# Earlier x_b/x_c hand-over steps in the vector schedule, and setup zero-fills shared with GpSimd

A Trainium2 kernel in raw Bass, reviewed for correctness before it was run.

## The reference

~~~python
import numpy as np
import jax
import jax.numpy as jnp
def _softmax(x, axis=-1):
    return jax.nn.softmax(x, axis=axis)
def _gelu(x):
    return jax.nn.gelu(x, approximate=True)
def _silu(x):
    return jax.nn.silu(x)
def _sigmoid(x):
    return jax.nn.sigmoid(x)
def _layernorm(x, axis=-1, eps=1e-05):
    m = jnp.mean(x, axis=axis, keepdims=True)
    v = jnp.var(x, axis=axis, keepdims=True)
    return (x - m) / jnp.sqrt(v + eps)
def _scatter_add(tgt, idx, src, axis=0):
    return tgt.at[idx].add(src)
def _segment_sum(src, seg, n):
    return jax.ops.segment_sum(src, seg, n)
kernel_name = 'mk_conv_preact_d2_conv_nhwc256_r2_d50e73'
def setup_inputs(seed: int=0):
    np.random.seed(seed)
    _w = jnp.asarray
    def _rec_inputs():
        import jax
        import jax.numpy as jnp
        _gk = jax.random.key(seed)
        x = -8.268e-05 + 0.9999 * jax.random.normal(jax.random.fold_in(_gk, 1), (32, 56, 56, 128), jnp.float32)
        return x
    x = _rec_inputs()
    def _L0_conv_setup():
        import jax, jax.numpy as jnp
        import numpy as np
        WIN = (7, 7)
        SHIFT = (3, 3)
        HEADS = 8
        def _rel_pos_index(wh, ww):
            ch, cw = np.meshgrid(np.arange(wh), np.arange(ww), indexing='ij')
            coords = np.stack([ch, cw]).reshape(2, -1)
            rel = (coords[:, :, None] - coords[:, None, :]).transpose(1, 2, 0)
            rel[:, :, 0] += wh - 1
            rel[:, :, 1] += ww - 1
            rel[:, :, 0] *= 2 * ww - 1
            return rel.sum(-1)
        def _attn_mask(pad_H, pad_W, ws, ss):
            m = np.zeros((pad_H, pad_W))
            h_slices = ((0, -ws[0]), (-ws[0], -ss[0]), (-ss[0], None))
            w_slices = ((0, -ws[1]), (-ws[1], -ss[1]), (-ss[1], None))
            cnt = 0
            for h in h_slices:
                for w in w_slices:
                    m[h[0]:h[1], w[0]:w[1]] = cnt
                    cnt += 1
            m = m.reshape(pad_H // ws[0], ws[0], pad_W // ws[1], ws[1])
            m = m.transpose(0, 2, 1, 3).reshape(-1, ws[0] * ws[1])
            diff = m[:, None, :] - m[:, :, None]
            return np.where(diff != 0, -100.0, 0.0).astype(np.float32)
        key = jax.random.key(seed)
        ks = jax.random.split(key, 6)
        B, H, W, C = (32, 56, 56, 128)
        return {'x': jax.random.normal(ks[0], (B, H, W, C), jnp.float32), 'qkv_weight': jax.random.normal(ks[1], (3 * C, C), jnp.float32) * 0.02, 'qkv_bias': jax.random.normal(ks[2], (3 * C,), jnp.float32) * 0.02, 'proj_weight': jax.random.normal(ks[3], (C, C), jnp.float32) * 0.02, 'proj_bias': jax.random.normal(ks[4], (C,), jnp.float32) * 0.02, 'rel_pos_table': jax.random.normal(ks[5], ((2 * WIN[0] - 1) * (2 * WIN[1] - 1), HEADS), jnp.float32) * 0.02}
    _L0_conv_all = _L0_conv_setup()
    _L0_conv_in = {k: v for k, v in _L0_conv_all.items() if k in ('qkv_weight', 'qkv_bias', 'proj_weight', 'proj_bias', 'rel_pos_table')}
    del _L0_conv_all
    def _L1_conv_setup():
        import jax, jax.numpy as jnp
        import numpy as np
        K_SIZE = 3
        CH_IN = 128
        NFILT = 128
        def _magnitude_aware_weight(w):
            scale = jax.lax.stop_gradient(jnp.mean(jnp.abs(w), axis=(0, 1, 2), keepdims=True))
            bw_no_grad = scale * jnp.sign(w)
            clipped = jnp.clip(w, -1.0, 1.0)
            return jax.lax.stop_gradient(bw_no_grad) - jax.lax.stop_gradient(clipped) + clipped
        key = jax.random.key(seed)
        k1, k2 = jax.random.split(key)
        x = jax.random.normal(k1, (32, 56, 56, CH_IN), dtype=jnp.float32)
        stdv = 1.0 / np.sqrt(K_SIZE * K_SIZE * CH_IN)
        w = jax.random.normal(k2, (K_SIZE, K_SIZE, CH_IN, NFILT), dtype=jnp.float32) * stdv
        pruning_mask = jnp.ones((K_SIZE * K_SIZE * CH_IN, NFILT), dtype=jnp.float32)
        return {'x': x, 'w': w, 'pruning_mask': pruning_mask}
    _L1_conv_all = _L1_conv_setup()
    _L1_conv_in = {k: v for k, v in _L1_conv_all.items() if k in ('w', 'pruning_mask')}
    del _L1_conv_all
    return {'x': x, 'L0_conv_qkv_weight': _L0_conv_in['qkv_weight'], 'L0_conv_qkv_bias': _L0_conv_in['qkv_bias'], 'L0_conv_proj_weight': _L0_conv_in['proj_weight'], 'L0_conv_proj_bias': _L0_conv_in['proj_bias'], 'L0_conv_rel_pos_table': _L0_conv_in['rel_pos_table'], 'L1_conv_w': _L1_conv_in['w'], 'L1_conv_pruning_mask': _L1_conv_in['pruning_mask']}
def reference(x, L0_conv_qkv_weight, L0_conv_qkv_bias, L0_conv_proj_weight, L0_conv_proj_bias, L0_conv_rel_pos_table, L1_conv_w, L1_conv_pruning_mask):
    import jax
    import jax.numpy as jnp
    def _L0_conv_ref(x, qkv_weight, qkv_bias, proj_weight, proj_bias, rel_pos_table):
        import jax, jax.numpy as jnp
        import numpy as np
        WIN = (7, 7)
        SHIFT = (3, 3)
        HEADS = 8
        def _rel_pos_index(wh, ww):
            ch, cw = np.meshgrid(np.arange(wh), np.arange(ww), indexing='ij')
            coords = np.stack([ch, cw]).reshape(2, -1)
            rel = (coords[:, :, None] - coords[:, None, :]).transpose(1, 2, 0)
            rel[:, :, 0] += wh - 1
            rel[:, :, 1] += ww - 1
            rel[:, :, 0] *= 2 * ww - 1
            return rel.sum(-1)
        def _attn_mask(pad_H, pad_W, ws, ss):
            m = np.zeros((pad_H, pad_W))
            h_slices = ((0, -ws[0]), (-ws[0], -ss[0]), (-ss[0], None))
            w_slices = ((0, -ws[1]), (-ws[1], -ss[1]), (-ss[1], None))
            cnt = 0
            for h in h_slices:
                for w in w_slices:
                    m[h[0]:h[1], w[0]:w[1]] = cnt
                    cnt += 1
            m = m.reshape(pad_H // ws[0], ws[0], pad_W // ws[1], ws[1])
            m = m.transpose(0, 2, 1, 3).reshape(-1, ws[0] * ws[1])
            diff = m[:, None, :] - m[:, :, None]
            return np.where(diff != 0, -100.0, 0.0).astype(np.float32)
        B, H, W, C = x.shape
        ws, ss = (list(WIN), list(SHIFT))
        for i in range(2):
            if (H, W)[i] <= ws[i]:
                ws[i] = (H, W)[i]
                ss[i] = 0
        hd = C // HEADS
        pad_b = (ws[0] - H % ws[0]) % ws[0]
        pad_r = (ws[1] - W % ws[1]) % ws[1]
        x = jnp.pad(x, ((0, 0), (0, pad_b), (0, pad_r), (0, 0)))
        pad_H, pad_W = (H + pad_b, W + pad_r)
        shifted = ss[0] + ss[1] > 0
        if shifted:
            x = jnp.roll(x, (-ss[0], -ss[1]), axis=(1, 2))
        nWh, nWw = (pad_H // ws[0], pad_W // ws[1])
        nW, N = (nWh * nWw, ws[0] * ws[1])
        x = x.reshape(B, nWh, ws[0], nWw, ws[1], C).transpose(0, 1, 3, 2, 4, 5).reshape(B * nW, N, C)
        qkv = x @ qkv_weight.T + qkv_bias
        qkv = qkv.reshape(B * nW, N, 3, HEADS, hd).transpose(2, 0, 3, 1, 4)
        q, k, v = (qkv[0], qkv[1], qkv[2])
        q = q * hd ** (-0.5)
        attn = jnp.einsum('whnd,whmd->whnm', q, k)
        rpb = rel_pos_table[np.asarray(_rel_pos_index(ws[0], ws[1]))]
        attn = attn + jnp.transpose(rpb, (2, 0, 1))[None]
        if shifted:
            mask = jnp.asarray(_attn_mask(pad_H, pad_W, ws, ss))
            attn = attn.reshape(B, nW, HEADS, N, N) + mask[None, :, None]
            attn = attn.reshape(B * nW, HEADS, N, N)
        attn = jax.nn.softmax(attn, axis=-1)
        x = jnp.einsum('whnm,whmd->whnd', attn, v).transpose(0, 2, 1, 3).reshape(B * nW, N, C)
        x = x @ proj_weight.T + proj_bias
        x = x.reshape(B, nWh, nWw, ws[0], ws[1], C).transpose(0, 1, 3, 2, 4, 5).reshape(B, pad_H, pad_W, C)
        if shifted:
            x = jnp.roll(x, (ss[0], ss[1]), axis=(1, 2))
        return x[:, :H, :W, :]
    def _L1_conv_ref(x, w, pruning_mask):
        import jax, jax.numpy as jnp
        import numpy as np
        K_SIZE = 3
        CH_IN = 128
        NFILT = 128
        def _magnitude_aware_weight(w):
            scale = jax.lax.stop_gradient(jnp.mean(jnp.abs(w), axis=(0, 1, 2), keepdims=True))
            bw_no_grad = scale * jnp.sign(w)
            clipped = jnp.clip(w, -1.0, 1.0)
            return jax.lax.stop_gradient(bw_no_grad) - jax.lax.stop_gradient(clipped) + clipped
        kernel = _magnitude_aware_weight(w) * pruning_mask.reshape(K_SIZE, K_SIZE, CH_IN, NFILT)
        out = jax.lax.conv_general_dilated(x, kernel, window_strides=(1, 1), padding='SAME', dimension_numbers=('NHWC', 'HWIO', 'NHWC'))
        return out
    def _gn(v, G=32, eps=1e-05):
        B_, H_, W_, C_ = v.shape
        g = v.reshape(B_, H_, W_, G, C_ // G)
        m = jnp.mean(g, axis=(1, 2, 4), keepdims=True)
        s = jnp.var(g, axis=(1, 2, 4), keepdims=True)
        return ((g - m) / jnp.sqrt(s + eps)).reshape(v.shape)
    def _ln_c(v, eps=1e-06):
        m = jnp.mean(v, axis=-1, keepdims=True)
        s = jnp.var(v, axis=-1, keepdims=True)
        return (v - m) / jnp.sqrt(s + eps)
    def _ln_t(v, eps=1e-05):
        m = jnp.mean(v, axis=-1, keepdims=True)
        s = jnp.var(v, axis=-1, keepdims=True)
        return (v - m) / jnp.sqrt(s + eps)
    def _to_tokens(v):
        B_, H_, W_, C_ = v.shape
        return v.reshape(B_, H_ * W_, C_)
    def _from_tokens(t, like):
        return t.reshape(like.shape)
    x = x + _L0_conv_ref(_gn(x), L0_conv_qkv_weight, L0_conv_qkv_bias, L0_conv_proj_weight, L0_conv_proj_bias, L0_conv_rel_pos_table)
    x = x + _L1_conv_ref(_gn(x), L1_conv_w, L1_conv_pruning_mask)
    return x
_drawn_inputs = setup_inputs
def setup_inputs(seed=0):
    import zlib
    import numpy as np
    out = dict(_drawn_inputs(seed))
    spreads = {}
    factors = {'L0_conv_qkv_weight': 6.827,
     'L0_conv_qkv_bias': 8.0,
     'L0_conv_proj_weight': 6.132,
     'L0_conv_proj_bias': 3.231,
     'L0_conv_rel_pos_table': 8.0}
    for name, (base, spread) in spreads.items():
        noise = np.random.default_rng([zlib.crc32(name.encode()), seed]).standard_normal(out[name].shape)
        drawn = base * np.exp(spread * noise) if base else spread * noise
        out[name] = jnp.asarray(drawn.astype(out[name].dtype))
    for name, factor in factors.items():
        out[name] = (out[name] * factor).astype(out[name].dtype)
    return out
~~~

## The kernel before

This version passed the check below.

Parts that the change does not touch are left out, as marked.

~~~python
from contextlib import ExitStack
import concourse.bass as bass
from concourse import mybir
ALU = mybir.AluOpType
ACT = mybir.ActivationFunctionType
AX = mybir.AxisListType
F32 = mybir.dt.float32
F16 = mybir.dt.float16
I32 = mybir.dt.int32
RMAX = bass.bass_isa.ReduceOp.max
IMGS, H, W, C = 32, 56, 56, 128
WIN, SHIFT, HEADS = 7, 3, 8
N = WIN * WIN
HD = C // HEADS
ROWS = H // WIN
NWIN = W // WIN
WP = NWIN // 2
PAIRS = HEADS // 2
UNITS = ROWS * PAIRS
ODD = 64
QP = ODD + N
RT = WIN * W
VW = 2 * HD + 2
TAPS = 9
PLANES, KW = 4, 3
TILE_ROWS = 8
TILES = H // TILE_ROWS
TP = TILE_ROWS * W
TPAIRS = TILE_ROWS // 2
PP = TPAIRS * W
SUB = 4
SP_ = TP // SUB
PIX = H * W
PAD = W + 2
EPS = 1e-5
TINY = 1e-30
RSQRT_SEED = 0x5F3759DF
NEWTON = 3
WRAP = W - SHIFT
LAG_T, LAG_PV = 2, 3
MID, END = 0, 1
OT_AT, PROJ_AT = 7, 9
XC_AT = {3: (1, 3), 4: (3, 5), 5: (5, 6), 7: (0, 1), 8: (6, 7)}
XB_AT = {5: (1, 3), 6: (3, 6), 8: (0, 1), 10: (6, 7)}
G2_JOBS = ((6, END), (7, MID))
NORM2_AT = 9
VHI_AT, VLO_AT = 10, 12
TIN_JOBS = ((10, END), (11, MID), (12, END), (13, MID), (14, END), (16, END), (18, END))
G1_JOBS = ((20, END), (22, MID))
NORM1_AT, HI_AT, LO_AT = 23, 24, 26
CONV_AT, CONV_STEPS = 12, 4
TOUT_LAG = 1
PLANE_ORDER = (1, 0, 2, 3)
CONV_PARTS = ((0, 3, 5), (3, 3, 4), (3, 3, 4), (4, 4, 0))
STEADY = 2
def live(i, shift=0):
    return not isinstance(i, int) or 0 <= i + shift < IMGS
def need(eng, sem, value):
    if not isinstance(value, int) or value > 0:
        eng.wait_ge(sem, value)
def misc_jobs(i):
    jobs = []
    for r in range(ROWS):
        for first, kind in ((OT_AT, "ot"), (PROJ_AT, "proj")):
            turn, u = divmod(first + PAIRS * r, UNITS)
            if live(i, -turn):
                jobs.append(((u, END), kind, r))
    for k in range(TILES):
        turn, u = tile_turned(k)
        if live(i, -1 - turn):
            jobs.append(((u, MID), "tout", k))
    for shift, kind, places in ((-1, "gn2", G2_JOBS), (1, "tin", TIN_JOBS), (1, "gn1", G1_JOBS)):
        if live(i, shift):
            jobs.extend((place, kind, n) for n, place in enumerate(places))
    return sorted(jobs)
def tile_done(k):
    return divmod(CONV_AT + CONV_STEPS * (k + 1) - 1, UNITS)
def tile_turned(k):
    return divmod(CONV_AT + CONV_STEPS * (k + 1) + TOUT_LAG, UNITS)
def half_done(k):
    return divmod(CONV_AT + CONV_STEPS * (k + 1) - 2, UNITS)
def misc_number(i, kind, index):
    if isinstance(i, int):
        before, order = sum(len(misc_jobs(j)) for j in range(-1, i)), misc_jobs(i)
# ... lines 85 to 96 left out
def build_block(nc, x, wqkv, bqkv, wproj, bproj, table, wconv, prune, ident_d, group_d, parity_d, mask_d, out):
    with ExitStack() as ctx:
        def sb(name, shape, dt=F32):
            return ctx.enter_context(nc.sbuf_tensor(name, shape, dt))
        def pb(name, shape):
            return ctx.enter_context(nc.psum_tensor(name, shape, F32))
        def sem(name):
            return ctx.enter_context(nc.semaphore(name))
        scores_ps = pb("scores_ps", [128, 2, 512])
        probsT_ps = pb("probsT_ps", [128, 512])
        attn_ps = pb("attn_ps", [128, 512])
        conv_ps = pb("conv_ps", [128, PLANES, 256])
        qkv_ps = pb("qkv_ps", [128, 512])
# ... lines 110 to 134 left out
        x_n = sb("x_n", [128, H + 2, W])
        tok_hi = sb("tok_hi", [128, ROWS * NWIN, ODD], F16)
        tok_lo = sb("tok_lo", [128, ROWS * NWIN, ODD], F16)
        plane = sb("plane", [128, 2, PLANES, TPAIRS, W])
        plane_hi = sb("plane_hi", [128, PLANES, H // 2, PAD], F16)
        plane_lo = sb("plane_lo", [128, PLANES, H // 2, PAD], F16)
        m_1, m_sum, m_diff = sb("m_1", [128, PP]), sb("m_sum", [128, PP]), sb("m_diff", [128, PP])
        conv_y = sb("conv_y", [128, TPAIRS, 2, W])
        x_out = sb("x_out", [SP_, TILES * SUB, C])
        q = sb("q", [128, 2, NWIN, N])
        k = sb("k", [128, 2, NWIN, 2, N])
        v = sb("v", [128, 2, NWIN, PAIRS, VW])
        s_sb = sb("s_sb", [128, 4, WP, 2, N])
        s_max = sb("s_max", [128, 4, 2 * WP])
        probs = sb("probs", [128, 2, WP, 2, ODD])
        probsT = sb("probsT", [128, 2, NWIN, N])
        recip = sb("recip", [128, 2, 2 * WP, 2])
        o_sb = sb("o_sb", [128, WP, C])
        oT_hi = sb("oT_hi", [128, WIN, W], F16)
        oT_lo = sb("oT_lo", [128, WIN, W], F16)
        class Norm:
            def __init__(self, name, chunks, uses):
                self.uses = uses
                self.stats = sb(f"{name}_stats", [128, chunks, 6])
                self.mv = sb(f"{name}_mv", [128, 2])
                self.mean = sb(f"{name}_mean", [128, 1])
                self.dev = sb(f"{name}_dev", [128, 1])
                self.var = sb(f"{name}_var", [128, 2])
                self.ve = sb(f"{name}_ve", [128, 1])
                self.half = sb(f"{name}_half", [128, 1])
                self.y = sb(f"{name}_y", [128, 1])
                self.t = sb(f"{name}_t", [128, 1])
                self.shift = sb(f"{name}_shift", [128, 1])
                self.stat = sem(f"{name}_stat")
                self.mv_ready = sem(f"{name}_mv_ready")
                self.var_ready = sem(f"{name}_var_ready")
                self.ready = sem(f"{name}_ready")
                self.ready_steps = sem(f"{name}_steps")
                self.newton = sem(f"{name}_newton")
                self.applied = sem(f"{name}_applied")
        gn1, gn2 = Norm("gn1", TILES, ROWS), Norm("gn2", ROWS + 1, TILES)
        const_in = sem("const_in")
        setup_v = sem("setup_v")
        rel_zeroed = sem("rel_zeroed")
        tap_sums, channel_max, channel_max_all = sem("tap_sums"), sem("channel_max"), sem("channel_max_all")
        qkv_scaled, proj_turned, proj_scaled = sem("qkv_scaled"), sem("proj_turned"), sem("proj_scaled")
        setup_pe = sem("setup_pe")
        setup_pool = sem("setup_pool")
        setup_done = sem("setup_done")
        x_loaded = [sem(f"x_loaded{t}") for t in range(TILES)]
        x_stored = [sem(f"x_stored{t}") for t in range(TILES)]
        misc_ready, misc_free = sem("misc_ready"), sem("misc_free")
        qkv_ready, qkv_free = sem("qkv_ready"), sem("qkv_free")
        dve_held, pool_held = sem("dve_held"), sem("pool_held")
        scores_ready = sem("scores_ready")
        biased = sem("biased")
        max_ready = sem("max_ready")
        sub_ready = sem("sub_ready")
        probs_ready = sem("probs_ready")
        probsT_ready = sem("probsT_ready")
        probsT_sb = sem("probsT_sb")
        attn_ready = sem("attn_ready")
        recip_ready = sem("recip_ready")
        attn_norm = sem("attn_norm")
        oT_hi_ready = sem("oT_hi_ready")
        xa_free = sem("xa_free")
        xc_ready = sem("xc_ready")
        tok_hi_ready, tok_lo_ready = sem("tok_hi_ready"), sem("tok_lo_ready")
        plane_ready = sem("plane_ready")
        plane_hi_ready, plane_lo_ready = sem("plane_hi_ready"), sem("plane_lo_ready")
        conv_half = sem("conv_half")
        conv_ready = sem("conv_ready")
        m1_ready = sem("m1_ready")
        conv_sums = sem("conv_sums")
        conv_out = sem("conv_out")
        x_tiles = x.rearrange("n (t a) w c -> n t (a w) c", t=TILES).rearrange("n t (s p) c -> n t p s c", p=SP_)
        out_tiles = out.rearrange("n (t a) w c -> n t (a w) c", t=TILES).rearrange("n t (s p) c -> n t p s c", p=SP_)
        def flat(t):
            return t[:].rearrange("p a b -> p (a b)")
        wc_raw = flat(x_b)[:, 0:TAPS * C].rearrange("p (t c) -> p t c", c=C)
        wc_mask = flat(x_b)[:, TAPS * C:2 * TAPS * C].rearrange("p (t c) -> p t c", c=C)
        wc_k = flat(x_c)[:, 0:TAPS * C].rearrange("p (t c) -> p t c", c=C)
        wc_clip = flat(x_c)[:, TAPS * C:2 * TAPS * C].rearrange("p (t c) -> p t c", c=C)
        wc_u = flat(x_b)[:, 0:PLANES * KW * C].rearrange("p (t c) -> p t c", c=C)
        wc_sum = flat(x_n)[:, 0:C]
        wc_neg = flat(x_n)[:, C:2 * C]
        wc_absmax = flat(x_n)[:, 2 * C:3 * C]
        wc_chmax = flat(x_n)[:, 3 * C:4 * C]
# ... lines 223 to 234 left out
                body(i)
        @block.sync
        def _(sp):
            loads = [
                (ident[:], ident_d), (group[:], group_d), (parity[:], parity_d),
                (w_in[:, 0:3, :], wqkv.rearrange("(t p) c -> p t c", p=128)), (w_in[:, 3, :], wproj),
                *((b_in[:, t:t + 1], bqkv[t * C:(t + 1) * C].rearrange("(p a) -> p a", a=1)) for t in range(3)),
                (b_in[:, 3:4], bproj.rearrange("(p a) -> p a", a=1)),
                (wc_raw, wconv.rearrange("a b i o -> i (a b) o")),
                (wc_mask, prune.rearrange("(t i) o -> i t o", i=C)),
                (mask, mask_d),
            ]
            for dst, src in loads:
                sp.dma_start(dst, src).then_inc(const_in, 16)
            for t in range(TILES):
                sp.dma_start(x_in[:, t * SUB:(t + 1) * SUB, :], x_tiles[0, t]).then_inc(x_loaded[t], 16)
            sp.wait_ge(rel_zeroed, 1)
            span = 2 * WIN - 1
            for half in range(2):
                for r1 in range(WIN):
                    src = bass.AP(tensor=table.tensor, offset=table.offset + r1 * span * HEADS,
                                  ap=[[HEADS, WIN], [span * HEADS, WIN], [1, WIN * HEADS]])
                    p0 = ODD * half + r1 * WIN
                    sp.dma_start(rel_rev[p0:p0 + WIN].rearrange("p (r c) h -> p r (c h)", c=WIN), src)\
                        .then_inc(const_in, 16)
            def body(i):
                for u in range(UNITS):
                    for kind, t in misc_at(i, u):
                        if kind == "tin" and live(i, 2):
                            sp.wait_ge(misc_ready, misc_number(i, kind, t) + 1)
                            sp.dma_start(x_in[:, t * SUB:(t + 1) * SUB, :], x_tiles[i + 2, t]).then_inc(x_loaded[t], 16)
                        if kind == "tout":
                            img = i - 1 - tile_turned(t)[0]
                            sp.wait_ge(misc_free, misc_number(i, kind, t) + 1)
                            sp.dma_start(out_tiles[img, t], x_out[:, t * SUB:(t + 1) * SUB, :]).then_inc(x_stored[t], 16)
            over_images(sp, body)
            for t in range(TILES):
                sp.wait_ge(x_stored[t], 16 * IMGS)
        @block.gpsimd
        def _(pool):
            pool.wait_ge(channel_max, 1)
            nc.gpsimd.partition_all_reduce(wc_chmax, wc_absmax, 128, RMAX).then_inc(setup_pool, 1)
            def newton(gn, img):
                tt = nc.gpsimd.tensor_tensor
                done = [0]
                def then(ins):
                    done[0] += 1
                    ins.then_inc(gn.newton, 1)
                    pool.wait_ge(gn.newton, img * (4 * NEWTON + 1) + done[0])
                pool.wait_ge(gn.ready_steps, (img + 1) * 3)
                for _ in range(NEWTON):
                    then(tt(gn.t[:], gn.y[:], gn.y[:], ALU.mult))
                    then(tt(gn.t[:], gn.t[:], gn.half[:], ALU.mult))
                    then(tt(gn.t[:], gn.t[:], three_halves[:], ALU.add))
                    then(tt(gn.y[:], gn.t[:], gn.y[:], ALU.mult))
                then(tt(gn.shift[:], gn.mean[:], gn.y[:], ALU.mult))
                tt(gn.shift[:], zero[:], gn.shift[:], ALU.subtract).then_inc(gn.ready, 1)
            pool.wait_ge(setup_done, 1)
            def body(i):
                for u in range(UNITS):
                    if live(i):
                        pool.wait_ge(max_ready, i * UNITS + u + 1)
                        s = s_sb[0:QP, u % 4].rearrange("p w h m -> p (w h) m")
                        top = s_max[0:QP, u % 4].unsqueeze(2).to_broadcast((QP, 2 * WP, N))
                        nc.gpsimd.tensor_tensor(s, s, top, ALU.subtract).then_inc(sub_ready, 1)
                    for gn, jobs, shift in ((gn1, G1_JOBS, 1), (gn2, G2_JOBS, -1)):
                        if u == jobs[1][0] + 1 and live(i, shift):
                            newton(gn, i + shift)
                    t, half = divmod(u - NORM2_AT, 2)
                    if 0 <= t < TILES and live(i, -1):
                        number = (i - 1) * TILES + t
                        if half == 0:
                            if t == 0:
                                pool.wait_ge(gn2.ready, i)
                                pool.wait_ge(xc_ready, i * len(XC_AT))
                                need(pool, plane_ready, (i - 1) * TILES * 2)
                                if live(i):
                                    pool.wait_ge(tok_lo_ready, (i + 1) * ROWS)
                                pool.sem_inc(pool_held, 1)
                            y0, y1 = t * TILE_ROWS + (t > 0), min((t + 1) * TILE_ROWS + 1, H)
                            nc.gpsimd.tensor_scalar(x_n[:, 1 + y0:1 + y1, :], x_c[:, y0:y1, :], gn2.y[:], gn2.shift[:],
                                                    ALU.mult, ALU.add).then_inc(gn2.applied, 1)
                            pool.wait_ge(gn2.applied, number + 1)
# ... lines 318 to 322 left out
                        for j in (2 * half, 2 * half + 1):
                            last = nc.gpsimd.tensor_tensor(plane[:, t % 2, j], *sums[j])
                        last.then_inc(plane_ready, 1)
                    row = u - NORM1_AT
                    if 0 <= row < ROWS and live(i, 1):
# ... lines 328 to 331 left out
                        for rows, cols, y0, x0 in roll_pieces(WIN, row * WIN):
                            n, m = rows.stop - rows.start, cols.stop - cols.start
                            rows = slice(1 + row * WIN + rows.start, 1 + row * WIN + rows.stop)
                            last = nc.gpsimd.tensor_scalar(x_n[:, rows, cols], x_a[:, y0:y0 + n, x0:x0 + m],
                                                           gn1.y[:], gn1.shift[:], ALU.mult, ALU.add)
                        last.then_inc(gn1.applied, 1)
            over_images(pool, body)
        @block.scalar
        def _(act):
            act.wait_ge(setup_done, 1)
            def exp_unit(i, g, slot):
                act.wait_ge(sub_ready, g + 1)
                need(act, probsT_ready, g - 1)
                nc.scalar.activation(probs[0:QP, slot % 2, :, :, 0:N], s_sb[0:QP, slot % 4], ACT.Exp)\
                    .then_inc(probs_ready, 1)
            def evacuate_probsT(i, g, slot):
# ... lines 348 to 351 left out
            def misc(i, u, place):
                for kind, t in misc_at(i, u, (place,)):
# ... lines 354 to 359 left out
                    if kind == "tin":
                        act.wait_ge(misc_ready, number + 1)
                        need(act, xa_free, (i + 1) * len(XB_AT) - (t < TILES - 1))
                        need(act, gn1.applied, (i + 1) * ROWS)
                        nc.scalar.copy(flat(x_a)[:, t * TP:(t + 1) * TP].rearrange("c (s p) -> c s p", s=SUB),
# ... lines 365 to 373 left out
            def body(i):
                for u in range(UNITS):
# ... lines 376 to 394 left out
                        elif j == 1:
                            for e in range(2):
                                last = nc.scalar.activation(k[:, slot, :, e, :], tokens, ACT.Identity,
                                                            bias=k_bias[:, e:e + 1], scale=k_scale[:, e:e + 1])
                        else:
                            parts = ([(0, 4, 0, 0), (0, 4, 1, 1)] if j == 2 else
                                     [(0, 4, 4, 0), (0, 3, 5, 1), (3, 1, 0, 1)])
                            vals = qkv_ps[:].rearrange("p (w a e d) -> p w a e d", w=NWIN // 2, e=2, d=HD)
                            for b, n, w0, e in parts:
                                half = slice(ODD * e, ODD * e + ODD)
                                last = nc.scalar.copy(v[half, slot, w0:w0 + n, :, e * HD:(e + 1) * HD],
                                                      vals[half, b:b + n, :, e, :])
                        last.then_inc(qkv_free, 1)
                    misc(i, u, END)
                    row = u - HI_AT
                    if 0 <= row < ROWS and live(i, 1):
                        act.wait_ge(gn1.applied, (i + 1) * ROWS + row + 1)
                        need(act, qkv_ready, (i * ROWS + row + 1) * 4)
                        nc.scalar.copy(
                            tok_hi[:, row * NWIN:(row + 1) * NWIN, 0:N].rearrange("p w (r c) -> p w r c", c=WIN),
                            x_n[:, 1 + row * WIN:1 + (row + 1) * WIN, :].rearrange("p r (w c) -> p w r c", c=WIN))\
                            .then_inc(tok_hi_ready, 1)
                    t, half = divmod(u - VHI_AT, 2)
                    if 0 <= t < TILES and live(i, -1):
                        act.wait_ge(plane_ready, ((i - 1) * TILES + t) * 2 + half + 1)
                        need(act, conv_ready, (i - 2) * TILES + t + 1)
                        two = slice(2 * half, 2 * half + 2)
                        nc.scalar.copy(plane_hi[:, two, t * TPAIRS:(t + 1) * TPAIRS, 1:W + 1], plane[:, t % 2, two])\
                            .then_inc(plane_hi_ready, 1)
            over_images(act, body)
        @block.vector
        def _(dve):
            done = [0]
            def step(ins):
                done[0] += 1
                ins.then_inc(setup_v, 1)
                dve.wait_ge(setup_v, done[0])
            vec = nc.vector
            step(vec.memset(rel_rev, 0.0))
            dve.sem_inc(rel_zeroed, 1)
            for buf, value in ((tok_hi, 0.0), (tok_lo, 0.0), (plane_hi, 0.0), (plane_lo, 0.0), (v, 0.0), (probs, 0.0),
                               (scores_ps, 0.0), (attn_ps, 1.0)):
                vec.memset(buf[:], value)
            vec.memset(three_halves[:], 1.5)
            vec.memset(zero[:], 0.0)
            step(vec.memset(ones, 1.0))
            for e in range(2):
                step(vec.memset(v[ODD * e:ODD * e + N, :, :, :, 2 * HD + e:2 * HD + e + 1], 1.0))
            dve.wait_ge(const_in, 16 * N_CONST)
            wide = (128, TAPS, C)
            by_tap = "p t c -> p c t"
            step(vec.tensor_reduce(wc_sum, wc_raw.rearrange(by_tap), AX.X, ALU.add, apply_absolute_value=True))
            dve.sem_inc(tap_sums, 1)
            dve.wait_ge(setup_pe, 1)
            step(vec.tensor_scalar(wc_neg, misc_ps[:, 0:C], -1.0 / (TAPS * C), None, ALU.mult))
            step(vec.tensor_scalar(wc_k, wc_raw, 0.0, None, ALU.is_gt))
            step(vec.scalar_tensor_tensor(out=wc_k, in0=wc_raw, scalar=0.0, in1=wc_k, op0=ALU.is_lt, op1=ALU.subtract))
            step(vec.tensor_tensor(wc_k, wc_k, wc_neg.unsqueeze(1).to_broadcast(wide), ALU.mult))
            step(vec.tensor_scalar(wc_clip, wc_raw, -1.0, 1.0, ALU.max, ALU.min))
            step(vec.tensor_tensor(wc_k, wc_k, wc_clip, ALU.subtract))
            step(vec.tensor_tensor(wc_k, wc_k, wc_clip, ALU.add))
            step(vec.tensor_tensor(wc_k, wc_k, wc_mask, ALU.mult))
            step(vec.tensor_reduce(wc_absmax, wc_k.rearrange(by_tap), AX.X, ALU.max, apply_absolute_value=True))
            dve.sem_inc(channel_max, 1)
            dve.wait_ge(setup_pool, 1)
            step(vec.tensor_scalar(wc_chmax, wc_chmax, TINY, None, ALU.max))
            dve.sem_inc(channel_max_all, 1)
            step(vec.reciprocal(wc_inv, wc_chmax))
            step(vec.tensor_tensor(wc_k, wc_k, wc_inv.unsqueeze(1).to_broadcast(wide), ALU.mult))
            g0, g1, g2 = (wc_k[:, KW * j:KW * (j + 1), :] for j in range(3))
            u0, u1, u2, u3 = (wc_u[:, KW * j:KW * (j + 1), :] for j in range(PLANES))
            step(vec.tensor_tensor(u0, g0, g2, ALU.add))
            step(vec.tensor_tensor(u1, u0, g1, ALU.add))
            step(vec.tensor_tensor(u2, u0, g1, ALU.subtract))
            step(vec.tensor_scalar(wc_u[:, KW:3 * KW, :], wc_u[:, KW:3 * KW, :], 0.5, None, ALU.mult))
            step(vec.tensor_copy(u0, g0))
            step(vec.tensor_copy(u3, g2))
            step(vec.tensor_copy(wc_hi[:], wc_u))
            step(vec.tensor_tensor(wc_lo[:], wc_u, wc_hi[:], ALU.subtract))
            dve.wait_ge(setup_pe, 2)
            step(vec.tensor_copy(wc_scale[:], misc_ps[:, 0:1]))
            step(vec.tensor_reduce(w_max[:, 0:3], w_in[:, 0:3, :], AX.X, ALU.max, apply_absolute_value=True))
            step(vec.tensor_scalar(w_max[:, 0:3], w_max[:, 0:3], TINY, None, ALU.max))
            step(vec.reciprocal(w_inv[:, 0:3], w_max[:, 0:3]))
            for t in range(3):
                step(vec.tensor_scalar(w_f[:, t, :], w_in[:, t, :], w_inv[:, t:t + 1], None, ALU.mult))
            dve.sem_inc(qkv_scaled, 1)
            dve.wait_ge(setup_pe, 3)
            step(vec.tensor_copy(w_f[:, 0:3, :], misc_ps[:, 0:3 * C].rearrange("p (t c) -> p t c", c=C)))
            step(vec.tensor_copy(w_in[:, 3, :], misc_ps[:, 3 * C:4 * C]))
            step(vec.tensor_scalar(w_f[:, 3, :], w_in[:, 3, :], w_max[:, 2:3], None, ALU.mult))
            step(vec.tensor_copy(bv2[:], b_in[:, 2:3].to_broadcast((128, 2))))
            dve.sem_inc(proj_turned, 1)
            dve.wait_ge(setup_pe, 4)
            step(vec.tensor_tensor(out_bias[:], misc_ps[:, C:C + 1], b_in[:, 3:4], ALU.add))
            step(vec.tensor_reduce(w_max[:, 3:4], misc_ps[:, 0:C], AX.X, ALU.max, apply_absolute_value=True))
            step(vec.tensor_scalar(w_max[:, 3:4], w_max[:, 3:4], TINY, None, ALU.max))
            step(vec.reciprocal(w_inv[:, 3:4], w_max[:, 3:4]))
            step(vec.tensor_scalar(w_in[:, 3, :], misc_ps[:, 0:C], w_inv[:, 3:4], None, ALU.mult))
            dve.sem_inc(proj_scaled, 1)
            dve.wait_ge(setup_pe, 5)
            step(vec.tensor_copy(w_f[:, 3, :], misc_ps[:, 0:C]))
            step(vec.tensor_copy(wT_hi[:], w_f[:]))
            step(vec.tensor_tensor(wT_lo[:], w_f[:], wT_hi[:], ALU.subtract))
            step(vec.tensor_scalar(q_scale[:], w_max[:, 0:1], HD ** -0.5, None, ALU.mult))
            step(vec.tensor_scalar(q_bias[:], b_in[:, 0:1], HD ** -0.5, None, ALU.mult))
            step(vec.tensor_scalar(k_scale[:], parity[:], w_max[:, 1:2], None, ALU.mult))
            step(vec.tensor_scalar(k_bias[:], parity[:], b_in[:, 1:2], None, ALU.mult))
            for m in range(N):
                last = vec.tensor_copy(rel[0:QP, :, m], rel_rev[0:QP, N - 1 - m, :])
            step(last)
            for a in range(2):
                for pair in range(PAIRS):
                    two = rel[0:QP, 2 * pair:2 * pair + 2, :]
                    last = vec.tensor_tensor(bias[0:QP, a, pair], two.unsqueeze(1).to_broadcast((QP, WP, 2, N)),
                                             mask[0:QP, a].unsqueeze(2).to_broadcast((QP, WP, 2, N)), ALU.add)
            step(last)
            for row in (0, H + 1):
                last = vec.memset(x_n[:, row, :], 0.0)
            last.then_inc(setup_done, 1)
            def norm_first(gn, img):
                dve.wait_ge(gn.stat, (img + 1) * gn.stats.shape[1])
                need(dve, gn.applied, img * gn.uses)
                dve.sem_inc(dve_held, 1)
                vec.bn_aggr(gn.mv[:], gn.stats[:].rearrange("p a b -> p (a b)")).then_inc(gn.mv_ready, 1)
            def norm_second(gn, img, number):
                dve.wait_ge(misc_ready, number + 1)
                vec.tensor_copy(gn.mean[:], misc_ps[:, 0:1]).then_inc(misc_free, 1)
                dve.wait_ge(misc_free, number + 1)
                dve.wait_ge(gn.mv_ready, img + 1)
                vec.tensor_tensor(gn.dev[:], gn.mv[:, 0:1], gn.mean[:], ALU.subtract).then_inc(gn.var_ready, 1)
                dve.wait_ge(gn.var_ready, img * 3 + 1)
                for c in range(2):
                    vec.scalar_tensor_tensor(out=gn.var[:, c:c + 1], in0=gn.dev[:], scalar=gn.dev[:], in1=gn.mv[:, 1:2],
                                             op0=ALU.mult, op1=ALU.add).then_inc(gn.var_ready, 1)
            def norm_third(gn, img, number, steps):
                dve.wait_ge(misc_ready, number + 1)
                n = [0]
                def then(ins):
                    n[0] += 1
                    ins.then_inc(gn.ready_steps, 1)
                    dve.wait_ge(gn.ready_steps, img * steps + n[0])
                vec.tensor_scalar(gn.ve[:], misc_ps[:, 0:1], EPS, None, ALU.add).then_inc(misc_free, 1)
                dve.wait_ge(misc_free, number + 1)
                then(vec.tensor_scalar(gn.half[:], gn.ve[:], -0.5, None, ALU.mult))
                then(vec.tensor_scalar(gn.t[:].bitcast(I32), gn.ve[:].bitcast(I32), 1, None, ALU.logical_shift_right))
                then(vec.tensor_scalar(gn.y[:].bitcast(I32), gn.t[:].bitcast(I32), -1.0, float(RSQRT_SEED), ALU.mult, ALU.add))
            norm_steps = 3
            def body(i):
                for u in range(UNITS):
                    n, rest = divmod(u - (LAG_PV + 2), 2)
                    if rest == 0 and live(i, 0 if n >= 0 else -1):
                        number, half = i * ROWS * 2 + n, n % 2
                        dve.wait_ge(attn_ready, (number + 1) * 2)
                        outputs = attn_ps[0:QP, 0:WP * 2 * VW].rearrange("p (a v) -> p a v", v=VW)
                        vec.reciprocal(recip[0:QP, half], outputs[:, :, 2 * HD:VW]).then_inc(recip_ready, 1)
                        dve.wait_ge(recip_ready, number + 1)
                        if half == 0 and (not isinstance(number, int) or number > 0):
# ... lines 553 to 573 left out
                    if live(i):
# ... lines 575 to 578 left out
                        vec.tensor_tensor(s_sb[0:QP, u % 4].rearrange("p w h m -> p (w h m)"),
                                          scores_ps[0:QP, u % 2, 0:WP * 2 * N],
                                          bias[0:QP, edge, u % PAIRS].rearrange("p w h m -> p (w h m)"), ALU.add)\
                            .then_inc(biased, 1)
# ... lines 583 to 586 left out
                    if 0 <= t < TILES and live(i, -1):
                        dve.wait_ge(plane_hi_ready, ((i - 1) * TILES + t) * 2 + half + 1)
                        two, at = slice(2 * half, 2 * half + 2), slice(t * TPAIRS, (t + 1) * TPAIRS)
                        vec.tensor_tensor(plane_lo[:, two, at, 1:W + 1], plane[:, t % 2, two],
                                          plane_hi[:, two, at, 1:W + 1], ALU.subtract).then_inc(plane_lo_ready, 1)
                    if u in XC_AT and live(i, -1):
                        t0, t1 = XC_AT[u]
                        need(dve, conv_out, (i - 2) * TILES + t1)
                        vec.tensor_copy(flat(x_c)[:, t0 * TP:t1 * TP], flat(x_b)[:, t0 * TP:t1 * TP]).then_inc(xc_ready, 1)
                    if u in XB_AT and live(i):
                        t0, t1 = XB_AT[u]
                        copied = [tiles[1] for tiles in XC_AT.values()].index(t1) + 1
                        need(dve, xc_ready, (i - 1) * len(XC_AT) + copied)
                        need(dve, gn2.stat, i * (ROWS + 1) - (2 if 0 < t0 and t1 < TILES else 0))
                        vec.tensor_scalar(flat(x_b)[:, t0 * TP:t1 * TP], flat(x_a)[:, t0 * TP:t1 * TP],
# ... lines 602 to 609 left out
                    for kind, t in misc_at(i, u):
                        number = misc_number(i, kind, t)
                        if kind == "proj":
                            dve.wait_ge(misc_ready, number + 1)
                            if t == 0:
                                dve.wait_ge(xa_free, (i + 1) * len(XB_AT) - 1)
                            if t == ROWS - 2:
                                dve.wait_ge(xa_free, i * len(XB_AT))
                            pieces = list(roll_pieces(WIN, t * WIN))
                            proj = misc_ps[:, 0:RT].rearrange("p (r w) -> p r w", w=W)
# ... lines 620 to 643 left out
                    for t in range(TILES):
                        turn, at = tile_done(t)
                        if u == at and live(i, -1 - turn):
# ... lines 647 to 659 left out
                            dve.wait_ge(conv_sums, number * 4 + 4)
                            dve.wait_ge(xc_ready, (img + 1) * len(XC_AT))
                            if t > 0 or not isinstance(img, int) or img > 0:
                                before = i - turn + (tile_turned(t - 1)[0] if t > 0 else tile_turned(TILES - 1)[0] - 1)
# ... lines 664 to 668 left out
                    if row < ROWS and live(i, 1 + turn):
                        dve.wait_ge(tok_hi_ready, (i + 1 + turn) * ROWS + row + 1)
                        at = slice(row * NWIN, (row + 1) * NWIN)
                        vec.tensor_tensor(
                            tok_lo[:, at, 0:N].rearrange("p w (r c) -> p w r c", c=WIN),
                            x_n[:, 1 + row * WIN:1 + (row + 1) * WIN, :].rearrange("p r (w c) -> p w r c", c=WIN),
                            tok_hi[:, at, 0:N].rearrange("p w (r c) -> p w r c", c=WIN), ALU.subtract)\
                            .then_inc(tok_lo_ready, 1)
            over_images(dve, body)
        @block.tensor
        def _(pe):
# ... lines 680 to 699 left out
            def scores(i, u):
# ... lines 701 to 705 left out
                for w in range(NWIN):
                    p0 = ODD * (w % 2)
                    last = mm(scores_ps[p0:p0 + N, u % 2, (w // 2) * 2 * N:(w // 2 + 1) * 2 * N],
                              q[at, r % 2, w, :], k[at, r % 2, w].rearrange("p e m -> p (e m)"), start=True, stop=True)
                last.then_inc(scores_ready, 1)
            def turn_probs(i, u):
# ... lines 712 to 714 left out
                for w in range(WP):
                    last = nc.tensor.transpose(probsT_ps[:, w * 128:w * 128 + QP],
                                               probs[0:QP, u % 2, w].rearrange("p e m -> p (e m)"), ident[0:QP, 0:QP])
                last.then_inc(probsT_ready, 1)
            def values(i, u):
# ... lines 720 to 725 left out
                for w in range(NWIN):
                    p0, wp = ODD * (w % 2), w // 2
                    at = (wp * 2 + pair % 2) * VW
                    last = mm(attn_ps[p0:p0 + N, at:at + VW], probsT[:, u % 2, w, :], v[:, r % 2, w, pair, :],
                              start=True, stop=True)
                last.then_inc(attn_ready, 1)
            def qkv(i, u):
# ... lines 733 to 739 left out
                if j < 2:
                    hi, lo = tok_hi[:, wins, 0:N], tok_lo[:, wins, 0:N]
                    last = three(qkv_ps[:, 0:RT].rearrange("p (w n) -> p w n", n=N),
                                 ((wT_hi[:, j, :], hi), (wT_hi[:, j, :], lo), (wT_lo[:, j, :], hi)))
                else:
# ... lines 745 to 747 left out
                    for col, parts, w in runs:
                        at, width = (row * NWIN + w) * ODD, parts.stop - parts.start
                        hi, lo = (t[:].rearrange("p w n -> p (w n)")[:, at:at + width] for t in (tok_hi, tok_lo))
                        last = three(qkv_ps[parts, col:col + C],
                                     ((hi, wT_hi[:, 2, :]), (lo, wT_hi[:, 2, :]), (hi, wT_lo[:, 2, :])))
# ... lines 753 to 781 left out
            def conv(i, u, place):
# ... lines 783 to 788 left out
                for n in range(first, first + CONV_PARTS[at][place]):
# ... lines 790 to 795 left out
                    if rest == 2 * KW:
                        pe.wait_ge(plane_lo_ready, (img * TILES + k) * 2 + half + 1)
                    w, p = ((wc_hi, plane_hi), (wc_lo, plane_hi), (wc_hi, plane_lo))[part]
                    last = mm(conv_ps[:, j, 0:PP].rearrange("p (r w) -> p r w", w=W), w[:, j * KW + dx, :],
                              p[:, j, k * TPAIRS:(k + 1) * TPAIRS, dx:dx + W],
# ... lines 801 to 827 left out
N_CONST = 12 + 2 * WIN
_INS = ["x", "L0_conv_qkv_weight", "L0_conv_qkv_bias", "L0_conv_proj_weight", "L0_conv_proj_bias",
# ... lines 830 to 848 left out
def kernel(**inputs):
# ... lines 850 to 855 left out
    for name, a in [(n, inputs[n]) for n in _INS] + list(_constants().items()):
        a = _np.ascontiguousarray(a)
        arrays[f"in_{name}_dram"] = a
        args.append(nc.dram_tensor(f"in_{name}_dram", a.shape, _mybir.dt.from_np(a.dtype), kind="ExternalInput").ap())
    args.append(nc.dram_tensor("out_0_dram", (IMGS, H, W, C), F32, kind="ExternalOutput").ap())
# ... lines 861 to 864 left out
~~~

## The change

The change moves the vector engine's per-image residual traffic to earlier steps of the 32-step turn. `XC_AT` copies the attention output from `x_b` to `x_c`, and `XB_AT` refills `x_b` from `x_a`, sooner after the data becomes final. It also moves the zero-fill of the four large fp16 buffers (`tok_hi`, `tok_lo`, `plane_hi`, `plane_lo`) to the idle GpSimd engine during setup. A new semaphore `zeroed` is collected by the vector engine before it announces `setup_done`.

~~~diff
--- before.py
+++ after.py
@@ -39,10 +39,10 @@
 WRAP = W - SHIFT
 LAG_T, LAG_PV = 2, 3
 MID, END = 0, 1
 OT_AT, PROJ_AT = 7, 9
-XC_AT = {3: (1, 3), 4: (3, 5), 5: (5, 6), 7: (0, 1), 8: (6, 7)}
-XB_AT = {5: (1, 3), 6: (3, 6), 8: (0, 1), 10: (6, 7)}
+XC_AT = {2: (1, 3), 3: (3, 5), 4: (5, 6), 6: (0, 1), 8: (6, 7)}
+XB_AT = {3: (1, 3), 4: (3, 6), 6: (0, 1), 10: (6, 7)}
 G2_JOBS = ((6, END), (7, MID))
 NORM2_AT = 9
 VHI_AT, VLO_AT = 10, 12
 TIN_JOBS = ((10, END), (11, MID), (12, END), (13, MID), (14, END), (16, END), (18, END))
@@ -178,9 +178,9 @@
         rel_zeroed = sem("rel_zeroed")
         tap_sums, channel_max, channel_max_all = sem("tap_sums"), sem("channel_max"), sem("channel_max_all")
         qkv_scaled, proj_turned, proj_scaled = sem("qkv_scaled"), sem("proj_turned"), sem("proj_scaled")
         setup_pe = sem("setup_pe")
-        setup_pool = sem("setup_pool")
+        setup_pool, zeroed = sem("setup_pool"), sem("zeroed")
         setup_done = sem("setup_done")
         x_loaded = [sem(f"x_loaded{t}") for t in range(TILES)]
         x_stored = [sem(f"x_stored{t}") for t in range(TILES)]
         misc_ready, misc_free = sem("misc_ready"), sem("misc_free")
@@ -271,8 +271,11 @@
             for t in range(TILES):
                 sp.wait_ge(x_stored[t], 16 * IMGS)
         @block.gpsimd
         def _(pool):
+            for buf in (tok_hi, tok_lo, plane_hi, plane_lo):
+                last = nc.gpsimd.memset(buf[:], 0.0)
+            last.then_inc(zeroed, 1)
             pool.wait_ge(channel_max, 1)
             nc.gpsimd.partition_all_reduce(wc_chmax, wc_absmax, 128, RMAX).then_inc(setup_pool, 1)
             def newton(gn, img):
                 tt = nc.gpsimd.tensor_tensor
@@ -431,10 +434,9 @@
                 dve.wait_ge(setup_v, done[0])
             vec = nc.vector
             step(vec.memset(rel_rev, 0.0))
             dve.sem_inc(rel_zeroed, 1)
-            for buf, value in ((tok_hi, 0.0), (tok_lo, 0.0), (plane_hi, 0.0), (plane_lo, 0.0), (v, 0.0), (probs, 0.0),
-                               (scores_ps, 0.0), (attn_ps, 1.0)):
+            for buf, value in ((v, 0.0), (probs, 0.0), (scores_ps, 0.0), (attn_ps, 1.0)):
                 vec.memset(buf[:], value)
             vec.memset(three_halves[:], 1.5)
             vec.memset(zero[:], 0.0)
             step(vec.memset(ones, 1.0))
@@ -508,8 +510,9 @@
                     two = rel[0:QP, 2 * pair:2 * pair + 2, :]
                     last = vec.tensor_tensor(bias[0:QP, a, pair], two.unsqueeze(1).to_broadcast((QP, WP, 2, N)),
                                              mask[0:QP, a].unsqueeze(2).to_broadcast((QP, WP, 2, N)), ALU.add)
             step(last)
+            dve.wait_ge(zeroed, 1)
             for row in (0, H + 1):
                 last = vec.memset(x_n[:, row, :], 0.0)
             last.then_inc(setup_done, 1)
             def norm_first(gn, img):
~~~

## The check

The check is the build for the chip, then a run in the instruction-level simulator with its race detector on. The run must end, and the outputs must be finite and agree with the reference within bounds. The ways it can end:

A. it passes
B. a data race: two accesses to the same memory (SBUF, PSUM or DRAM) that nothing orders, a PSUM bank conflict among them
C. a semaphore race: a wait that different increments can meet, or an increment or clear that is not ordered with a wait and can change what the wait sees
D. deadlock or hang: instructions wait on each other for ever, whether the build finds the cycle, the simulator stops, or the run times out
E. NaN or inf turns up in an output or on the way
F. wrong values: finite, but they differ from the reference by more than the check allows
G. a read of memory that was never written or still holds another tile's data, or an access out of bounds
H. the build refuses the kernel: no space, an operand or instruction that the hardware rules do not allow, or a check of the builder such as low-precision accumulation
I. the chip stops the program with an error

## The review, before the run

**Setup memsets.** GpSimd issues four memsets and only the last carries `zeroed`. Each Q7 core works in order, so completion of the last covers the earlier ones. The passing version already signals Pool groups this way (`last.then_inc(plane_ready, 1)`). DVE runs `dve.wait_ge(zeroed, 1)` before the instruction that raises `setup_done`. ACT waits on `setup_done` before writing `tok_hi` or `plane_hi`. PE's visible read of `plane_lo` padding follows `plane_lo_ready`, which descends from ACT; its `plane_hi` and token reads should descend the same way from `plane_hi_ready` and `tok_hi_ready`.

There is no cycle: Pool does its memsets before waiting on `channel_max`, and DVE reaches the `zeroed` wait after `setup_pool`. `zeroed` has one increment and one wait. The `step` count is unchanged, because the removed memsets were not stepped. Setup views such as `mask` and `rel_rev` cannot overlap these buffers, since their DMAs would already have raced with the old memsets.

**XC: is x_b final?** `UNITS` is 32. Projection row r lands at u = 9+4r, so row 5 is at 29, row 6 at u=1 of the next turn and row 7 at u=5, all END. Row r covers image rows 7r+3 to 7r+9 modulo 56.
- u=2, tiles 1–2 (rows 8–23): needs projection rows 0–2, done.
- u=3, tiles 3–4 (rows 24–39): needs up to row 5, done at 29 of the previous turn.
- u=4, tile 5 (rows 40–47): needs row 6, done at u=1.
- u=6, tile 0 (rows 0–7): needs row 7, done at u=5 END.
- u=8, tile 6: unchanged.

**XC: is x_c free?** The wait is `need(dve, conv_out, (i - 2) * TILES + t1)`. `tile_done` gives 15, 19, 23, 27, 31, then u=3 and u=7 of the next turn. Tile 5 is released at u=3 and overwritten at u=4; tile 4 is released at 31 and overwritten at u=3; tile 6 is released at u=7 and overwritten at u=8. `conv_out` for tile t1-1 also implies that Pool's gn2 read reached row 8·t1, so halo reads are covered.

**XB against XC.** The end tiles of XC are [3, 5, 6, 1, 7].
- XB(1,3) at u=3 needs 1 copy, issued at u=2.
- XB(3,6) at u=4 needs 3; the third is issued earlier in the same step.
- XB(0,1) at u=6 needs 4; the fourth is likewise issued just before.
- XB(6,7) at u=10 needs 5, issued at u=8.

**XB against projection and statistics.** Middle tiles wait for `gn2.stat` at 9i-2, meaning rows 0–6, available after u=1. Tile 0 waits for 9i, available after u=5. Row 7 of the old image writes rows 52–55 and 0–2, which the early refills of rows 8–47 do not touch.

**x_a.** DVE has waited on `tok_hi_ready` by u=1, and that follows ACT's image load in program order. ACT's reuse waits on `xa_free`; the XB order and count are kept, so `(i + 1) * len(XB_AT) - 1` still means tiles 0–5. Projection row 0 at u=9 waits for the same three refills, now at 3, 4 and 6.

**Deadlock.** Every wait added to an earlier step is on a DVE semaphore raised earlier in DVE program order. For i=0 the targets are zero or negative, or the job is not live; for i=1 the `conv_out` targets are zero or negative.

**Least trusted place.** XC(0,1) at u=6 is now one step after row 7 writes `x_b`, ahead of any statistics aggregation at u=6. In the last turn (i=32) there is no scores work to add a DVE completion wait. The order then rests on the projection job itself. `bn_stats` must read the fresh `x_b`, so a completion wait should follow the add; `norm_second` shows that style with `dve.wait_ge(misc_free, number + 1)`. Those lines are not shown, but the old version needed the same wait.

**Numerics.** No arithmetic, shape or dtype changes.

A 92%, B 4%, C 0.5%, D 1.5%, E 0.3%, F 0.7%, G 0.5%, H 0.4%, I 0.1%

Forecast: A.

## The result

The version passed the check.

## Which parts matter

Each of these was run through the same check:

- the change without its part at lines 275 to 275 (from `pool.wait_ge(channel_max, 1)`) of the kernel before: deadlocked ("DeadlockException: Deadlock detected! / simulate(): machine quiescent with 14 timeline(s) still parked — deadlock: /   core 0 I-1472: parked on SemWait { wait: SyncWait { sync_type: semaphore, id: 126, ant_name: Some("setup_done"), wait_mode: sem_ge_imm, wait_value: Some(1), wait_reg: None }, receive_overhead_ns: 4 }")
- the change without its part at lines 512 to 512 (from `for row in (0, H + 1):`) of the kernel before: passed the check

## Why

**Setup zero-fills.** The GpSimd code issues the four memsets, then `last.then_inc(zeroed, 1)`, then waits for `channel_max`, then runs `partition_all_reduce`, which raises `setup_pool`. The vector code waits for `setup_pool`, later reaches `dve.wait_ge(zeroed, 1)`, and only afterwards issues the instruction that raises `setup_done`. No GpSimd wait stands before the memsets, so there is no cycle.

The run without the GpSimd part shows the pairing. The vector engine stops at `dve.wait_ge(zeroed, 1)`, which comes before its `last.then_inc(setup_done, 1)`, and nothing raises `zeroed`. Waiters on `setup_done` then park for ever, and the tool names one on `setup_done`. That run hung before it could show what missing zeros would do.

The run without `dve.wait_ge(zeroed, 1)` passed, so under this check the wait is not needed for the order. The likely reason is the older path: memsets precede `partition_all_reduce` on GpSimd, whose `setup_pool` the vector engine collects before `setup_done`. Were the memsets placed after that reduce, this path would be gone. Placed after `pool.wait_ge(setup_done, 1)`, they would deadlock. Neither was run.

**Reading `x_b` earlier.** With `UNITS` = 32, projection row r is an END job at step 9+4r, so rows 5, 6 and 7 fall at 29, then 1 and 5 of the next turn. Row r covers image rows 7r+3 to 7r+9 modulo 56, so row 7 writes rows 52–55 and 0–2. Tile 0 is copied at step 6, one step after. In the vector body the `XC_AT` block stands before the `misc_at` loop. At step 5 the copy would be issued before row 7's write and would take stale rows (not run). The other copies have room: tiles 1–2 at 2, tiles 3–4 at 3, tile 5 at 4.

**Overwriting `x_c` earlier.** The guard is `need(dve, conv_out, (i - 2) * TILES + t1)`. `tile_done` puts the last step of tile 4 at 31, of tile 5 at 3 and of tile 6 at 7, the last two a turn later. The copies that need them are at 3, 4 and 8. For tile 5 the margin is one step. At step 3 the wait would stand before the `tile_done` block of that same step. If that block raises `conv_out`, the vector engine would wait on itself. Its increment is in lines left out, and this was not run.

**Refilling `x_b` earlier.** The end bounds in `XC_AT` (one past the last tile) are 3, 5, 6, 1 and 7, so the four refills need 1, 3, 4 and 5 copies. At steps 4 and 6 the needed copy is issued in the same step, and the `XC_AT` block comes first. Middle refills wait for `gn2.stat` at 9i-2, which leaves out the two counts that appear to be row 7's. Row 7 does not touch rows 8–47. The tile 0 refill waits for all 9i.

The number and order of refills did not change. `xa_free` at 4(i+1)-1 therefore still means tiles 0–5, both for projection row 0 at step 9 and for the loads.

**Not settled.** No run isolates the `XC_AT` and `XB_AT` edit. That it holds rests on the whole version passing and on the counts above. The `gn2.stat` and `xa_free` increments are also in left-out lines.

## On a chip

The Trainium skill's "GPSIMD Engine Reference" says successive Pool instructions are not a barrier between the Q7 cores, though each core takes them in order and an instruction completes only when all eight have finished. With `dve.wait_ge(zeroed, 1)` kept, the zero-fills are signalled on completion of the last memset; whether the version without that wait is equally safe on a chip is not run. Nothing shown measures the gain from the new steps on hardware.

## The review in hindsight

The forecast was right. The deciding step was the count of projection rows against copy steps and of `tile_done` against `conv_out`. It found the tight places: tile 0 one step after row 7, and tile 5 released at step 3 and overwritten at step 4. The claim that there is no cycle through `zeroed` also holds.

Two points are weaker. The review presents `dve.wait_ge(zeroed, 1)` as the order for the zero-fills. It mentions `setup_pool` only to rule out a cycle, not as a second path, and the run without the wait passed. It also says "Every wait added to an earlier step is on a DVE semaphore raised earlier in DVE program order", though the increments of `conv_out` and `gn2.stat` are in left-out lines. That was an inference stated as a finding.

## What to carry to other kernels

When work in a hand-synchronised schedule moves earlier, compute the step of the last producer and of the last reader for each region. Then check which block comes first in the body when two fall in the same step. When setup work moves to another engine, pair its increment with its wait: here, taking away the increment while the wait stayed hung the whole kernel. A wait that can be removed without failing may be doubled by an older path, so find that path before relying on either one.
